# A change to a kernel

A Trainium2 kernel in raw Bass. Each change is traced through the code before it is run; then its result is given, and at the end why.

## The inputs

The reference program's inputs, by name, type and shape:

~~~text
L0_attn_a_x: float32 [8, 1024, 256]
L0_attn_a_in_proj_w: float32 [1024, 256]
L0_attn_a_in_proj_b: float32 [1024]
L0_attn_a_conv_w: float32 [512, 1, 4]
L0_attn_a_conv_b: float32 [512]
L0_attn_a_x_proj_w: float32 [32, 512]
L0_attn_a_x_proj_b: float32 [32]
L0_attn_a_dt_proj_w: float32 [512, 512]
L0_attn_a_dt_proj_b: float32 [512]
L0_attn_a_A_log: float32 [512, 16]
L0_attn_a_D_param: float32 [512]
L0_attn_a_out_proj_w: float32 [256, 512]
L0_attn_a_out_proj_b: float32 [256]
L0_attn_a_norm_alpha: float32 [256]
L0_attn_a_norm_bias: float32 [256]
L0_attn_a_in_norm_alpha: float32 [256]
L0_attn_a_in_norm_bias: float32 [256]
L0_attn_b_Wq: float32 [256, 256]
L0_attn_b_bq: float32 [256]
L0_attn_b_Wk: float32 [256, 256]
L0_attn_b_bk: float32 [256]
L0_attn_b_Wv: float32 [256, 256]
L0_attn_b_bv: float32 [256]
L0_attn_b_Wo: float32 [256, 256]
L0_attn_b_bo: float32 [256]
L0_ffn_router_w: float32 [16, 256]
L0_ffn_router_b: float32 [16]
L0_ffn_expert_w: float32 [16, 256, 256]
~~~

## The kernel

This version passes the check below. Parts that the changes do not touch are left out, as marked.

~~~python
import math
from contextlib import ExitStack
import concourse.bass as bass
from concourse import mybir
NB, L, D = 8, 1024, 256
E, N, TAPS = 512, 16, 4
P = 128
NT = L // P
NTILES = NB * NT
KD, EB = D // P, E // P
CH = 16
NC = P // CH
SL = CH + 1
ST = EB * N
HT = P // 2
HC = NC // 2
QT = P // 4
QC = NC // 4
RB = 32
X, TOPK = 16, 6
ROUTER = 15
DECAYS = (0, 6, 13, 19, 30, 37, 50, 64, 64)
AHEAD = 64
def build(nc, dram, out):
    f32, bf16 = mybir.dt.float32, mybir.dt.bfloat16
    ALU, ACT, AX = mybir.AluOpType, mybir.ActivationFunctionType, mybir.AxisListType
    ctx = ExitStack()
    with ctx:
        def sb(name, shape, dt=f32):
            return ctx.enter_context(nc.sbuf_tensor(name, shape, dt))
        def sig(name):
            return ctx.enter_context(nc.semaphore(name))
        w_in = sb("w_in", [P, KD, 2 * E])
        w_dt = sb("w_dt", [P, EB, E])
        w_xp = sb("w_xp", [P, EB, RB])
        w_out = sb("w_out", [P, EB, D])
        w_r = sb("w_r", [P, KD, X])
        w_x = sb("w_x", [P, KD, X * D])
        ident = sb("ident", [P, P])
        b_in = sb("b_in", [P, 2 * EB])
        cw = sb("cw", [P, EB, TAPS])
        cb = sb("cb", [P, EB])
        b_dt = sb("b_dt", [P, EB])
        dpar = sb("dpar", [P, EB])
        aneg = sb("aneg", [P, ST])
        b_xp = sb("b_xp", [RB, 1])
        ga_in = sb("ga_in", [P, KD])
        be_in = sb("be_in", [P, KD])
        ob_row = sb("ob_row", [P, D])
        ga_row = sb("ga_row", [P, D])
        be_row = sb("be_row", [P, D])
        bo_row, hmask = ob_row, be_row[:, 0:P]
        rb_row = sb("rb_row", [P, X])
        b_qkv = sb("b_qkv", [P, 3, KD])
        resident = [(aneg, "A_log"), (ident, "ident"), (cw, "cw"), (dpar, "dpar"), (b_in, "b_in"), (cb, "cb"),
                    (b_dt, "b_dt"), (b_xp, "b_xp"), (ga_in, "ga_in"), (be_in, "be_in"),
                    (w_in, "w_in"), (w_xp, "w_xp"), (w_dt, "w_dt")]
        rows = [(w_out, "w_out"), (ob_row, "ob_row"), (ga_row, "ga_row"), (be_row, "be_row"), (rb_row, "rb_row"),
                (w_r, "w_r"), (w_x, "w_x"), (b_qkv, "b_qkv")]
        c_eps6 = sb("c_eps6", [P, 1])
        zr = [sb(f"zr{k}", [P, ST, P]) for k in range(2)]
        hb = [sb(f"hb{k}", [P, ST, SL]) for k in range(2)]
        prod = [sb(f"prod{k}", [P, N, EB, QT]) for k in range(2)]
        bbc = [sb(f"bbc{k}", [P, N, HT]) for k in range(2)]
        cbc = [sb(f"cbc{k}", [P, N, HT]) for k in range(2)]
        xt = [sb(f"xt{k}", [P, D]) for k in range(2)]
        x1b = [sb(f"x1b{k}", [P, D]) for k in range(2)]
        xn = sb("xn", [P, D])
        xnT = sb("xnT", [P, KD, P])
        xin = sb("xin", [P, EB, P + TAPS - 1])
        sg = sb("sg", [P, EB, P])
        yg = sg
        sz = [sb(f"sz{k}", [P, EB, P]) for k in range(2)]
        xcv = [sb(f"xcv{k}", [P, EB, P]) for k in range(2)]
# ... lines 75 to 85 left out
        r1b = [sb(f"r1b{k}", [P, 1]) for k in range(2)]
        carry = sb("carry", [P, NT // 2])
        sc = sb("sc", [P, 16])
        sq = sb("sq", [P, ST])
# ... lines 90 to 107 left out
        AW = KD * L
        def half_major(h, n):
            return big[h][:, n * AW:(n + 1) * AW].rearrange("p (j l) -> p j l", j=KD)
# ... lines 111 to 116 left out
        TG = 512
        NG = L // TG
        def rows_of(bufs, t):
            per = bufs[0].shape[1] * bufs[0].shape[2] // D
            return bufs[t // per][:].rearrange("p a b -> p (a b)")[:, (t % per) * D:(t % per + 1) * D]
        def x_rows(n):
            return rows_of((hb, sz + u)[n // NT % 2], n % NT)
        def x3_rows(n):
            return rows_of((bbc, cbc)[n // NT % 2], n % NT)
        F0, F1, YP, G0, G1 = (ctx.enter_context(nc.psum_tensor(f"ps{k}", [P, 512], f32)) for k in range(5))
        trio = ctx.enter_context(nc.psum_tensor("ps_dA", [P, 3 * 512], f32))
        BC, M1, M0 = (trio[:, b * 512:(b + 1) * 512] for b in range(3))
        dA = trio[:, 0:ST * SL]
        dA3 = dA.rearrange("p (a s) -> p a s", s=SL)
        nf = trio[:, ST * SL + 16:ST * SL + 16 + EB]
        G = (G0, G1)
        G4 = (G0, G1, F0, F1)
        XP = 512 - P
        QUAD = (BC, YP, F0, F1)
        s_w2 = sig("s_w2")
        s_w, s_setup, s_aexp, s_zero = sig("s_w"), sig("s_setup"), sig("s_aexp"), sig("s_zero")
        s_settle, s_passed = sig("s_settle"), sig("s_passed")
        dve_m = ("st1", "mv1", "vp", "den", "sx1", "nx", "keep", "xib", "zb", "xcc", "bcv", "dtb", "scan", "nr",
                 "st0", "hs", "yg", "o1", "o2", "st3", "mv3", "vc3", "se3", "r3", "o3", "o4")
        act_m = ("xn", "carry", "lnp", "r1", "qs", "xnTs", "ez", "lz", "ss", "ex", "lx", "sx", "edt", "ldt", "zr", "dA", "sq", "nl",
                 "ne", "ln3", "sd3")
        pool_m = ("sz", "xcv", "u", "bt", "prodp", "x1")
        pe_m = ("xnT", "xi", "z", "conv", "bc", "dtp", "y", "op")
        sp_m = ("x", "xr", "bcd", "bb0", "bb1", "cc0", "cc1")
        dve_x = ("st", "mv", "nmm", "lgb", "nm", "router", "ac")
        act_x = ("ln", "rs", "nmr", "xn", "xTs", "ex")
        pe_x = ("xT", "lg", "mm")
        sp_x = ("o_even", "o_odd")
        dve_a = ("st", "mv", "xn", "qk1", "qk2", "hm", "cv", "qs", "ks", "s1", "s2", "hn", "cw", "cs", "cc", "mx", "nm",
                 "rs", "rl", "v", "kvm", "og", "x2", "x3")
        act_a = ("ln", "rn", "xTs", "pjs", "l1", "r1", "l2", "r2", "sa", "e", "kvs")
        pe_a = ("xT", "pj", "cv0", "si", "so", "cw0", "ci", "co", "kvT", "kv0", "om", "om2")
        sp_a = ("x_even", "x_odd")
        A = {n: sig("a_" + n) for n in dve_a + act_a + pe_a + sp_a}
        s_wa, s_wc = sig("s_wa"), sig("s_wc")
        M = {n: sig("m_" + n) for n in dve_m + act_m + pool_m + pe_m + sp_m}
        R = {n: sig("x_" + n) for n in dve_x + act_x + pe_x + sp_x}
        R["o"] = (R["o_even"], R["o_odd"])
        A["x"] = (A["x_even"], A["x_odd"])
        def head_start(eng, *groups):
            for d, names in groups:
                for n in names:
                    eng.sem_inc(d[n], AHEAD)
        def tile_of(t, b, r):
            return t[bass.ds(b, 1), bass.ds(r * P, P), :].rearrange("a p d -> p (a d)")
        def flat_tile(t, i):
            v = t.rearrange("b (t p) d -> (b t) p d", p=P)
            return v[bass.ds(i, 1), :, :].rearrange("a p d -> p (a d)")
        def pipeline(eng, step, first=4):
            edge = {-3: "L", -2: "LF", -1: "LFG", 0: "LFGS", 1: "LFGSB", 2: "LFGSBX", NTILES - 3: "FGSBXY",
                    NTILES - 2: "GSBXY", NTILES - 1: "SBXY", NTILES: "BXY", NTILES + 1: "XY", NTILES + 2: "Y"}
            for i in range(-3, first):
                step(i, i % 2, edge.get(i, "LFGSBXY"))
            with eng.Fori(first // 2, NTILES // 2 - 2) as j:
                for k in range(2):
                    step(j * 2 + k, k, "LFGSBXY")
            for i in range(NTILES - 4, NTILES + 2):
                step(i, i % 2, edge.get(i, "LFGSBXY"))
        def min_tiles(n, stages):
            return n if "G" in stages else NTILES
        def products_done(eng, i, c):
            eng.wait_ge(M["prodp"], AHEAD + i * NC + c + 1)
        def merged(slot):
            for b in range(NB + 1):
                for t in range(NT):
                    for p in range(X // 2):
                        slot(b, t, p)
        LATE = (12, 15, 19, 22, 27, 28, 31, 32)
        F2 = (F0, YP)
        def norm_bank(n):
            return (F2 if n < NT else (F0, F1))[n % 2]
        def routed(b, t):
            n = (b - 1) * NT + t + 1
            return n if 0 <= n < NTILES else None
        def flat(t):
            return t[:].rearrange("p a b -> p (a b)")
        def chunk_product(c):
            t0, tq = (c % HC) * CH, (c % QC) * CH
            return (prod[(c // QC) % 2][:].rearrange("p n e t -> p e n t")[:, :, :, tq:tq + CH],
                    hb[c % 2][:].rearrange("p (e n) s -> p e n s", e=EB)[:, :, :, 1:SL],
                    cbc[c // HC][:, :, t0:t0 + CH].rearrange("p (e n) s -> p e n s", e=1).broadcast_to([P, EB, N, CH]))
        block = ctx.enter_context(nc.Block())
        x2d, bcd = dram["x2d"], dram["bcd"]
        @block.sync
        def _(sp):
            for t, n in resident:
                sp.dma_start(t[:], dram[n]).then_inc(s_w, 16)
            head_start(sp, (M, sp_m), (R, sp_x), (A, sp_a))
            def passed():
                sp.sem_inc(s_passed, 1)
            def spread_rows(k, w, h):
                return bcd[k, h, w].partition_broadcast(P)
            def step(i, k, stages):
                if "S" in stages:
                    sp.wait_ge(M["bt"], AHEAD + i * NC)
                    sp.dma_start(bbc[1][:], spread_rows(k, 0, 1)).then_inc(M["bb1"], 16)
                if "B" in stages:
                    sp.wait_ge(M["x1"], AHEAD + i - 1)
                    sp.dma_start(xt[1][:], flat_tile(dram["x"], i - 1)).then_inc(M["xr"], 16)
                if "S" in stages:
                    products_done(sp, i - 1, NC - 1)
                    sp.dma_start(cbc[1][:], spread_rows(k, 1, 1)).then_inc(M["cc1"], 16)
                if "L" in stages:
                    sp.wait_ge(M["xn"], AHEAD + i + 3)
                    sp.dma_start(xt[0][:], flat_tile(dram["x"], i + 3)).then_inc(M["x"], 16)
                if "G" in stages:
                    sp.wait_ge(M["bcv"], AHEAD + i + 2)
                    sp.dma_start(bcd[1 - k].rearrange("h w n t -> (w n) h t"),
                                 bcv[:].rearrange("r (h t) -> r h t", h=2)).then_inc(M["bcd"], 16)
                    sp.wait_ge(M["bcd"], AHEAD + (i + 2) * 16)
                    passed()
                    sp.wait_ge(M["bt"], AHEAD + i * NC + HC)
                    sp.dma_start(bbc[0][:], spread_rows(1 - k, 0, 0)).then_inc(M["bb0"], 16)
                    products_done(sp, i, HC - 1)
                    sp.dma_start(cbc[0][:], spread_rows(1 - k, 1, 0)).then_inc(M["cc0"], 16)
                if isinstance(i, int) and i == NTILES:
                    first_batch()
                if "Y" in stages:
                    sp.wait_ge(R["ac"], AHEAD + (i - 2) * (X + 1))
                    sp.dma_start(flat_tile(x2d, i - 3), macc[1 - k][:]).then_inc(R["o"][1 - k], 16)
            def batch(b):
                for n in range(b * NT, (b + 1) * NT):
                    sp.dma_start(x_rows(n), flat_tile(x2d, n)).then_inc(A["x"][b % 2], 16)
            def first_batch():
                products_done(sp, NTILES - 1, NC - 1)
# ... lines 247 to 249 left out
                sp.wait_ge(M["y"], AHEAD + NTILES * 4)
                sp.dma_start(w_a, dram["w_qkvo"]).then_inc(s_wa, 16)
                sp.wait_ge(M["o4"], AHEAD + NTILES)
                sp.dma_start(bo_row[:], dram["bo_row"]).then_inc(s_wc, 16)
                sp.dma_start(hmask, dram["hmask"]).then_inc(s_wc, 16)
            pipeline(sp, step)
            step(NTILES + 2, 0, "Y")
            for k in range(2):
                sp.wait_ge(R["o"][k], AHEAD + NTILES // 2 * 16)
            for b in range(NB + 1):
# ... lines 260 to 262 left out
                for n in range(max(b - 1, 0) * NT, b * NT):
                    sp.wait_ge(R["ac"], AHEAD + (n + NTILES + 1) * (X + 1))
                    sp.dma_start(flat_tile(out, n), macc[n % 2][:]).then_inc(R["o"][n % 2], 16)
            for k in range(2):
                sp.wait_ge(R["o"][k], AHEAD + NTILES * 16)
        @block.gpsimd
        def _(g):
            head_start(g, (M, pool_m))
            TT = nc.gpsimd.tensor_tensor
            def product(i, k, c):
                g.wait_ge(M["hs"], AHEAD + i * NC + c + 1)
                g.wait_ge(M["cc0" if c < HC else "cc1"], AHEAD + (i + 1) * 16)
                g.wait_ge(M["y"], AHEAD + i * 4 + c // QC - 1)
                dst, states, cc = chunk_product(c)
                TT(dst, states, cc, ALU.mult).then_inc(M["prodp"], 1)
            def inputs(i, k, c):
                g.wait_ge(M["u"], AHEAD + i + 1)
                g.wait_ge(M["bb0" if c < HC else "bb1"], AHEAD + (i + 1) * 16)
                products_done(g, i if c >= 2 else i - 1, (c - 2) % NC)
                t0, half = c * CH, c // HC
                TT(hb[c % 2][:].rearrange("p (e n) s -> p e n s", e=EB)[:, :, :, 1:SL],
                   u[k][:, :, t0:t0 + CH].rearrange("p e (n s) -> p e n s", n=1).broadcast_to([P, EB, N, CH]),
                   bbc[half][:, :, t0 - half * HT:t0 - half * HT + CH].rearrange("p (e n) s -> p e n s", e=1)
                   .broadcast_to([P, EB, N, CH]), ALU.mult).then_inc(M["bt"], 1)
            def extra(i, k, c, stages):
# ... lines 288 to 298 left out
                if c == 7 and "B" in stages:
                    g.wait_ge(M["o4"], AHEAD + i)
                    g.wait_ge(R["ac"], AHEAD + (i - 3) * (X + 1) + 1)
                    TT(x1b[1 - k][:], oo[:], xt[1][:], ALU.add).then_inc(M["x1"], 1)
            def step(i, k, stages):
                for c in range(NC):
                    if c == 0 and "B" in stages:
                        product(i - 1, 1 - k, NC - 1)
                    if c > 0 and "S" in stages:
                        product(i, k, c - 1)
                    if c < NC - 1 and "S" in stages:
                        inputs(i, k, c + 1)
                    extra(i, k, c, stages)
                if "G" in stages:
                    inputs(i + 1, 1 - k, 0)
            g.wait_ge(s_w, 16 * len(resident))
            pipeline(g, step)
        @block.scalar
        def _(a):
            act = nc.scalar.activation
            nc.scalar.preload_act_table_set("natural_log_exp_and_others")
            head_start(a, (M, act_m), (R, act_x), (A, act_a))
            a.wait_ge(s_w, 16 * len(resident))
            for t, n in rows:
                a.dma_start(t[:], dram[n]).then_inc(s_w2, 16)
            a.wait_ge(s_setup, 1)
            act(aneg[:], aneg[:], ACT.Exp).then_inc(s_aexp, 1)
            a.wait_ge(s_setup, 2)
            def decays(i, k, lo, hi):
                if lo == 0:
                    a.wait_ge(M["ldt"], AHEAD + i + 1)
                    a.wait_ge(M["dA"], AHEAD + (i - 1) * NC)
                for s in range(lo, hi):
                    last = act(zr[k][:, s, :], dt[:, s // N, :], ACT.Relu, bias=10.0, scale=aneg[:, s:s + 1])
                if hi == ST:
                    last.then_inc(M["zr"], 1)
            def exponentials(i, k, c):
                if c == 0:
                    a.wait_ge(M["zr"], AHEAD + i + 1)
                a.wait_ge(M["scan"], AHEAD + i * NC + c)
                act(dA3[:, :, 1:SL], zr[k][:, :, c * CH:(c + 1) * CH], ACT.Exp, bias=-10.0).then_inc(M["dA"], 1)
            def squares(i, c):
                q = i * NC + c
                a.wait_ge(M["scan"], AHEAD + q + 1)
                act(sq[:], hb[c % 2][:, :, CH:SL].rearrange("p a b -> p (a b)"), ACT.Square).then_inc(M["sq"], 1)
            def norms(i, c):
                q = i * NC + c
                a.wait_ge(M["nr"], AHEAD + q + 1)
                act(nrl[:], nrs[:], ACT.Ln, bias=1e-12).then_inc(M["nl"], 1)
                a.wait_ge(M["nl"], AHEAD + q + 1)
                a.wait_ge(M["hs"], AHEAD + q)
                act(nf, nrl[:], ACT.Exp, scale=-0.5, bias=math.log(10.0)).then_inc(M["ne"], 1)
            def route_norm(n):
                a.wait_ge(R["mv"], AHEAD + n + 1)
                act(ms[:, 0:1], mmv[:, 1:2], ACT.Ln, bias=1e-5).then_inc(R["ln"], 1)
                a.wait_ge(R["ln"], AHEAD + n + 1)
                act(ms[:, 1:2], ms[:, 0:1], ACT.Exp, scale=-0.5).then_inc(R["rs"], 1)
                a.wait_ge(R["nmm"], AHEAD + n + 1)
                a.wait_ge(R["rs"], AHEAD + n + 1)
                act(ms[:, 14:15], ms[:, 13:14], ACT.Identity, scale=ms[:, 1:2]).then_inc(R["nmr"], 1)
            def route_norm2(n, x):
                a.wait_ge(R["nmr"], AHEAD + n + 1)
                a.wait_ge(R["xT"], AHEAD + n)
                act(mxn[:], x, ACT.Identity, bias=ms[:, 14:15], scale=ms[:, 1:2]).then_inc(R["xn"], 1)
            def route_copy(n, k, bank):
                a.wait_ge(R["xT"], AHEAD + n + 1)
                a.wait_ge(R["mm"], AHEAD + (n - 1) * 8)
                act(flat(mxT[k]), bank[:, 0:D], ACT.Copy).then_inc(R["xTs"], 1)
            def route_init(n, k, x, stored):
                a.wait_ge(R["router"], AHEAD + n * ROUTER + 11)
                stored()
                a.wait_ge(R["ac"], AHEAD + n * (X + 1))
                act(macc[k][:], x, ACT.Identity, bias=ms[:, 12:13]).then_inc(R["ac"], 1)
            def route_exp(n):
                a.wait_ge(R["nm"], AHEAD + n + 1)
                act(ex[:, 0:X], lgt[:], ACT.Exp, bias=ms[:, 2:3], accum_out=ms[:, 3:4]).then_inc(R["ex"], 1)
            table = ["ln"]
            def ln_exp():
                if table[0] != "ln":
                    nc.scalar.preload_act_table_set("natural_log_exp_and_others")
                table[0] = "ln"
            def sigmoid(o, x, **kw):
                table[0] = "sigmoid"
                return act(o, x, ACT.Sigmoid, **kw)
            def norm_scale(n):
                k = n % 2
                ln_exp()
                a.wait_ge(A["mv"], AHEAD + n + 1)
                act(sc[:, 2 * k:2 * k + 1], mv[:, k, 1:2], ACT.Ln, bias=1e-5).then_inc(A["ln"], 1)
                a.wait_ge(A["ln"], AHEAD + n + 1)
                act(sc[:, 2 * k + 1:2 * k + 2], sc[:, 2 * k:2 * k + 1], ACT.Exp, scale=-0.5).then_inc(A["rn"], 1)
            def norm_copy(n):
                t = n % NT
                a.wait_ge(A["xT"], AHEAD + n + 1)
                act(xTa[:, :, t * P:(t + 1) * P], norm_bank(n)[:, 0:D].rearrange("p (j l) -> p j l", j=KD),
                    ACT.Copy).then_inc(A["xTs"], 1)
            def step(i, k, stages):
                L_, F, G_, S_, B, X_ = (n in stages for n in "LFGSBX")
                kept = None
                if k == 0:
                    kept = (NT // 2 - 1 if (i + 2) % NT == 0 else 0) if isinstance(i, int) else i // 2 % (NT // 2)
                for c in range(NC):
                    if isinstance(i, int) and i == NTILES + 1:
                        norm_scale(c)
                        if c > 0:
                            norm_copy(c - 1)
                    if c == 0 and F:
                        a.wait_ge(M["nx"], AHEAD + i + 3)
                        a.wait_ge(M["xnT"], AHEAD + i + 2)
                        act(xn[:], xt[0][:], ACT.Identity, bias=sc[:, 13:14], scale=sc[:, 7:8]).then_inc(M["xn"], 1)
                    if c == 1 and X_:
                        route_norm2(i - 2, x1b[k][:])
# ... lines 411 to 415 left out
                    if S_:
                        squares(i, c)
                    if S_ and c < NC - 1:
                        exponentials(i, k, c + 1)
                    elif G_ and c == NC - 1:
                        exponentials(i + 1, 1 - k, 0)
                    if S_:
                        norms(i, c)
                    if c == 0 and X_:
                        route_norm(i - 2)
                    if c == 0 and F:
                        a.wait_ge(M["xnT"], AHEAD + i + 3)
                        a.wait_ge(M["z"], AHEAD + i + 2)
                        for j in range(KD):
                            act(xnT[:, j, :], F0[:, j * P:(j + 1) * P], ACT.Identity, bias=be_in[:, j:j + 1],
                                scale=ga_in[:, j:j + 1]).then_inc(M["xnTs"], 1)
                    if c == 1:
                        if F:
                            a.wait_ge(M["conv"], AHEAD + i + 2)
                            history, ends = xin[:, :, 0:TAPS - 1], xin[:, :, P:]
                            if kept is None:
                                act(history, ends, ACT.Copy).then_inc(M["carry"], 1)
                            else:
                                act(history, ends, ACT.Identity, scale=carry[:, bass.ds(kept, 1)]).then_inc(M["carry"], 1)
                        if X_:
                            route_copy(i - 2, k, F1)
                    if c == 2 and G_:
                        a.wait_ge(M["zb"], AHEAD + i + 2)
                        a.wait_ge(M["xcv"], AHEAD + i + 2)
                        a.wait_ge(M["op"], AHEAD + (i if B else 0))
                        act(sg[:], zt[:], ACT.Exp, scale=-1.0).then_inc(M["ez"], 1)
                        a.wait_ge(M["ez"], AHEAD + i + 2)
                        act(sg[:], sg[:], ACT.Ln, bias=1.0).then_inc(M["lz"], 1)
                        a.wait_ge(M["lz"], AHEAD + i + 2)
                        act(sg[:], sg[:], ACT.Exp, scale=-1.0).then_inc(M["ss"], 1)
# ... lines 451 to 460 left out
                    if c == 7:
                        if F:
                            a.wait_ge(M["dtb"], AHEAD + (i + 3) * EB)
                            for e in range(EB):
                                last = act(dtt[:, e, :], dtt[:, e, :], ACT.Exp, bias=b_dt[:, e:e + 1])
                            last.then_inc(M["edt"], 1)
                            a.wait_ge(M["edt"], AHEAD + i + 3)
                            a.wait_ge(M["u"], AHEAD + (i + 2 if G_ else 0))
                            act(dt[:], dtt[:], ACT.Ln, bias=1.0).then_inc(M["ldt"], 1)
                        if X_:
                            route_init(i - 2, k, x1b[k][:], lambda: a.wait_ge(R["o"][k], AHEAD + (i - 2 - k) * 8))
                    if G_ and DECAYS[c] < DECAYS[c + 1]:
                        decays(i + 1, 1 - k, DECAYS[c], DECAYS[c + 1])
                    if c == 4 and F:
                        a.wait_ge(M["xcc"], AHEAD + i + 3)
                        a.wait_ge(M["sz"], AHEAD + (i + 2 if G_ else 0))
                        act(sg[:], xcv[k][:], ACT.Exp, scale=-1.0).then_inc(M["ex"], 1)
                        a.wait_ge(M["ex"], AHEAD + i + 3)
                        act(sg[:], sg[:], ACT.Ln, bias=1.0).then_inc(M["lx"], 1)
                        a.wait_ge(M["lx"], AHEAD + i + 3)
                        act(sg[:], sg[:], ACT.Exp, scale=-1.0).then_inc(M["sx"], 1)
            pipeline(a, step, first=6)
            a.wait_ge(s_w2, 16 * len(rows))
            def group(m):
                return m // NG, slice(m % NG * TG, (m % NG + 1) * TG)
            def log_of(b, m, dst, mmd, done, c0):
                j, g = group(m)
                a.wait_ge(A["cv"], AHEAD + b + 1)
                a.wait_ge(A[mmd], AHEAD + b * 4 + m + 1)
                ln_exp()
                act(dst[:, j, g], QUAD[m][:], ACT.Ln, bias=ac[:, c0 + j:c0 + j + 1]).then_inc(A[done], 1)
            def reciprocal_of(b, m, dst, ready, done):
                j, g = group(m)
                a.wait_ge(A[ready], AHEAD + b * 4 + m + 1)
                ln_exp()
                act(dst[:, j, g], dst[:, j, g], ACT.Exp, scale=-1.0).then_inc(A[done], 1)
            def attend(b, s):
                if s < 12:
                    w, (j, g) = s // 4, group(s % 4)
# ... lines 500 to 546 left out
                        route_norm2(r, x)
                    if p == 3:
                        route_copy(r, k, M0)
                    if p == 5:
                        ln_exp()
                        route_exp(r)
                if b < NB and s != 56:
                    attend(b, s)
                if n is not None and p == 7:
                    route_init(r, k, x, lambda: a.wait_ge(R["o"][k], AHEAD + (r - k) * 8))
            norm_copy(NT - 1)
            merged(slot)
        @block.tensor
        def _(pe):
            mm = nc.tensor.matmul
            head_start(pe, (M, pe_m), (R, pe_x), (A, pe_a))
            pe.wait_ge(s_w, 16 * len(resident))
            pe.wait_ge(s_zero, 3)
            def sum_states(i, h):
                products_done(pe, i, (h + 1) * QC - 1)
                for n in range(N):
                    last = mm(YP[:, h * P:(h + 1) * P], ident[:],
                              prod[h % 2][:, n, :, :].rearrange("p e t -> p (e t)"), start=False, stop=(h == 3 and n == N - 1))
                last.then_inc(M["y"], 1)
            def route(n, k, bank):
                pe.wait_ge(R["xn"], AHEAD + n + 1)
                pe.wait_ge(R["lgb"], AHEAD + n)
                for j in range(KD):
                    last = nc.tensor.transpose(bank[:, j * P:(j + 1) * P], mxn[:, j * P:(j + 1) * P], ident[:])
                last.then_inc(R["xT"], 1)
            def logits(n, k, bank):
                pe.wait_ge(R["xTs"], AHEAD + n + 1)
                for j in range(KD):
                    last = mm(bank[:, D:D + X], mxT[k][:, j, :], w_r[:, j, :], start=(j == 0), stop=(j == KD - 1))
                last.then_inc(R["lg"], 1)
            def experts_mm(n, k, lo, hi, banks=G, fresh=False):
                for p in range(lo, hi):
                    r = p - len(banks) + (0 if p >= len(banks) else X // 2)
                    if fresh and p < len(banks):
                        pe.wait_ge(R["ac"], AHEAD + n * (X + 1))
                    else:
                        pe.wait_ge(R["ac"], AHEAD + n * (X + 1) + 2 * r + 3 - (0 if p >= len(banks) else X + 1))
                    for j in range(KD):
                        last = mm(banks[p % len(banks)][:], mxT[k][:, j, :], w_x[:, j, p * 512:(p + 1) * 512],
                                  start=(j == 0), stop=(j == KD - 1))
                    last.then_inc(R["mm"], 1)
            def skip(i, k):
                for e in range(EB):
                    mm(YP[:].rearrange("p (h e t) -> p e h t", h=4, e=EB)[:, e, :, :], ddp[:, e, :],
                       xcv[k][:, e, :].rearrange("p (h t) -> p h t", h=4), start=(e == 0), stop=False)
            def transposes(n):
                pe.wait_ge(A["xn"], AHEAD + n + 1)
                pe.wait_ge(A["xTs"], AHEAD + n - 1)
                for j in range(KD):
                    last = nc.tensor.transpose(norm_bank(n)[:, j * P:(j + 1) * P], xn[:, j * P:(j + 1) * P], ident[:])
                last.then_inc(A["xT"], 1)
            def step(i, k, stages):
                F, S_, B, X_, Y = (n in stages for n in "FSBXY")
                if isinstance(i, int) and i == 1:
                    pe.wait_ge(s_w2, 16 * len(rows))
                for c in range(NC):
                    if c < 7 and Y:
                        experts_mm(i - 3, 1 - k, c + 1, c + 2)
                    if isinstance(i, int) and i == NTILES + 1 and c > 0:
                        if c == 1:
                            pe.wait_ge(M["dtb"], AHEAD + NTILES * EB)
                            pe.wait_ge(M["o2"], AHEAD + NTILES)
                        transposes(c - 1)
                    if c == 0 and F:
                        pe.wait_ge(M["xn"], AHEAD + i + 3)
                        pe.wait_ge(M["dtb"], AHEAD + (i + 2) * EB)
                        for j in range(KD):
                            last = nc.tensor.transpose(F0[:, j * P:(j + 1) * P], xn[:, j * P:(j + 1) * P], ident[:])
                        last.then_inc(M["xnT"], 1)
                    if c == 0 and B:
                        sum_states(i - 1, 3)
                    if c == 1:
                        if X_:
                            pe.wait_ge(M["bcv"], AHEAD + min_tiles(i + 2, stages))
                            route(i - 2, k, F1)
                        if F:
                            pe.wait_ge(M["xnTs"], AHEAD + (i + 3) * KD)
                            for m in range(EB):
                                for j in range(KD):
                                    last = mm(F0[:, m * P:(m + 1) * P], w_in[:, j, m * P:(m + 1) * P],
                                              xnT[:, j, :], start=(j == 0), stop=(j == KD - 1))
                            last.then_inc(M["xi"], 1)
                    if c == 2:
                        if B:
                            pe.wait_ge(M["yg"], AHEAD + i)
                            for e in range(EB):
                                last = mm(YP[:, 0:D], yg[:, e, :], w_out[:, e, :], start=(e == 0), stop=(e == EB - 1))
                            last.then_inc(M["op"], 1)
                        if X_:
                            logits(i - 2, k, F1)
                    if c == 3 and S_:
                        pe.wait_ge(M["o2"], AHEAD + (i if B else 0))
                        pe.wait_ge(M["xcv"], AHEAD + i + 1)
                        skip(i, k)
                        sum_states(i, 0)
                    if c == 4 and F:
                        pe.wait_ge(M["xib"], AHEAD + i + 3)
                        for e in range(EB):
                            for t in range(TAPS):
                                last = mm(F0[:, e * P:(e + 1) * P], dcw[:, e * TAPS + t, :], xin[:, e, t:t + P],
                                          start=(t == 0), stop=(t == TAPS - 1))
                        last.then_inc(M["conv"], 1)
                        if X_:
                            pe.wait_ge(R["lgb"], AHEAD + i - 1)
                        pe.wait_ge(M["bcv"], AHEAD + i + 2)
                        for m in range(EB):
                            for j in range(KD):
                                last = mm(F1[:, m * P:(m + 1) * P], w_in[:, j, (EB + m) * P:(EB + m + 1) * P],
                                          xnT[:, j, :], start=(j == 0), stop=(j == KD - 1))
                        last.then_inc(M["z"], 1)
                    if c == 5 and S_:
                        sum_states(i, 1)
                    if c == 6 and F:
                        pe.wait_ge(M["xcv"], AHEAD + i + 3)
                        pe.wait_ge(M["zb"], AHEAD + i + 3)
                        for e in range(EB):
                            last = mm(F1[0:RB, XP:XP + P], w_xp[:, e, :], xcv[k][:, e, :], start=(e == 0),
                                      stop=(e == EB - 1))
                        last.then_inc(M["bc"], 1)
                        pe.wait_ge(M["xcc"], AHEAD + i + 3)
                        for m in range(EB):
                            for e in range(EB):
                                last = mm(F0[:, m * P:(m + 1) * P], w_dt[:, e, m * P:(m + 1) * P], xcv[k][:, e, :],
                                          start=(e == 0), stop=(e == EB - 1))
                        last.then_inc(M["dtp"], 1)
                    if c == 7:
                        if X_ and not (isinstance(i, int) and i == NTILES + 1):
                            experts_mm(i - 2, k, 0, 1)
                        if S_:
                            sum_states(i, 2)
            pipeline(pe, step)
            pe.wait_ge(s_wa, 16)
            def by_group(ms_, lhs, src, done, before):
                for m in ms_:
                    j, g = m // NG, m % NG
                    before(m)
                    mm(QUAD[m][:], lhs[j], src[:, j, g * TG:(g + 1) * TG], start=True, stop=True).then_inc(A[done], 1)
            def columns_of(first, done):
                for m in range(4):
                    last = mm(M1[:, m:m + 1], mats[:, first + m, :], c_eps6[:], start=True, stop=True)
                last.then_inc(A[done], 1)
            def attend(b, s):
# ... lines 694 to 775 left out
        def _(v):
            V = nc.vector
            TT, TS, STT = V.tensor_tensor, V.tensor_scalar, V.scalar_tensor_tensor
# ... lines 779 to 781 left out
            V.memset(dA3[:, :, 0:1], 0.0).then_inc(s_setup, 1)
            v.wait_ge(s_w, 16 * len(resident))
            v.wait_ge(s_aexp, 1)
            TS(aneg[:], aneg[:], -1.0, None, ALU.mult).then_inc(s_setup, 1)
            def settle():
                v.sem_inc(s_settle, 1)
            def bias4(t):
                return t.rearrange("p (e t) -> p e t", t=1).broadcast_to([P, EB, P])
            def bank4(t):
                return t[:].rearrange("p (e t) -> p e t", e=EB)
            def scan(i, k, c):
                q = i * NC + c
                cur = hb[c % 2]
                v.wait_ge(M["dA"], AHEAD + q + 1)
                v.wait_ge(M["bt"], AHEAD + q + 1)
                v.wait_ge(M["st0"], AHEAD + q)
                states = cur[:].rearrange("p a b -> p (a b)")
                V.tensor_tensor_scan(states, dA, states, 0.0, ALU.mult,
                                     ALU.add).then_inc(M["scan"], 1)
            def reduce(i, c):
                q = i * NC + c
                v.wait_ge(M["sq"], AHEAD + q + 1)
                v.wait_ge(M["nl"], AHEAD + q)
                V.tensor_reduce(nrs[:], sq[:].rearrange("p (e n) -> p e n", e=EB), AX.X, ALU.add).then_inc(M["nr"], 1)
            def bound(i, c, top=1.0):
                q = i * NC + c
                cur, nxt = hb[c % 2], hb[(c + 1) % 2]
                v.wait_ge(M["ne"], AHEAD + q + 1)
                last = cur[:, :, CH:SL].rearrange("p (e n) s -> p e (n s)", e=EB)
                factor = nf.rearrange("p (e t) -> p e t", t=1).broadcast_to([P, EB, N])
                STT(nxt[:, :, 0:1].rearrange("p (e n) s -> p e (n s)", e=EB), factor, top, last, ALU.min, ALU.mult)\
                    .then_inc(M["st0"], 1)
                STT(last, factor, 1.0, last, ALU.min, ALU.mult).then_inc(M["hs"], 1)
            def route_norm1(n, x):
                V.bn_stats(mst[:], x).then_inc(R["st"], 1)
                v.wait_ge(R["st"], AHEAD + n + 1)
                settle()
                V.bn_aggr(mmv[:], mst[:]).then_inc(R["mv"], 1)
                v.wait_ge(R["mv"], AHEAD + n + 1)
                v.wait_ge(R["nmr"], AHEAD + n)
                TS(ms[:, 13:14], mmv[:, 0:1], -1.0, None, ALU.mult).then_inc(R["nmm"], 1)
            def route_logits(n, bank):
                v.wait_ge(R["lg"], AHEAD + n + 1)
                TT(lgt[:], bank[:, D:D + X], rb_row[:], ALU.add).then_inc(R["lgb"], 1)
            def route_scores(n):
                v.wait_ge(R["lgb"], AHEAD + n + 1)
                settle()
                V.max(mx8[:], lgt[:]).then_inc(R["router"], 1)
                v.wait_ge(R["router"], AHEAD + n * ROUTER + 1)
                TS(ms[:, 2:3], mx8[:, 0:1], -1.0, None, ALU.mult).then_inc(R["nm"], 1)
            def route_step(n, step):
                if step == 0:
                    v.wait_ge(R["ex"], AHEAD + n + 1)
                    V.reciprocal(ms[:, 4:5], ms[:, 3:4]).then_inc(R["router"], 1)
                elif step == 1:
                    settle()
                    V.max(t8[:], ex[:, 0:X]).then_inc(R["router"], 1)
                elif step == 2:
                    v.wait_ge(R["router"], AHEAD + n * ROUTER + 3)
                    V.memset(t8[:, TOPK:8], -1.0).then_inc(R["router"], 1)
                elif step == 3:
                    V.tensor_reduce(ms[:, 5:6], t8[:, 0:TOPK], AX.X, ALU.add).then_inc(R["router"], 1)
                elif step == 4:
                    v.wait_ge(R["router"], AHEAD + n * ROUTER + 4)
                    settle()
                    V.match_replace(rest[:], t8[:], ex[:], 0.0).then_inc(R["router"], 1)
                elif step == 5:
                    v.wait_ge(R["router"], AHEAD + n * ROUTER + 5)
                    TS(ms[:, 6:7], ms[:, 5:6], ms[:, 4:5], 1e-10, ALU.mult, ALU.add).then_inc(R["router"], 1)
                elif step == 6:
                    v.wait_ge(R["router"], AHEAD + n * ROUTER + 7)
                    V.reciprocal(ms[:, 7:8], ms[:, 6:7]).then_inc(R["router"], 1)
                elif step == 7:
                    v.wait_ge(R["router"], AHEAD + n * ROUTER + 8)
                    TS(ms[:, 8:9], ms[:, 5:6], ms[:, 4:5], ms[:, 7:8], ALU.mult, ALU.mult).then_inc(R["router"], 1)
                elif step == 8:
                    v.wait_ge(R["router"], AHEAD + n * ROUTER + 9)
                    TS(ms[:, 9:10], ms[:, 8:9], 1e-10, None, ALU.max).then_inc(R["router"], 1)
                    TS(ms[:, 12:13], ms[:, 8:9], 1e-10, None, ALU.mult).then_inc(R["router"], 1)
                elif step == 9:
                    v.wait_ge(R["router"], AHEAD + n * ROUTER + 10)
                    V.reciprocal(ms[:, 10:11], ms[:, 9:10]).then_inc(R["router"], 1)
                elif step == 10:
                    v.wait_ge(R["router"], AHEAD + n * ROUTER + 12)
                    TS(ms[:, 11:12], ms[:, 4:5], ms[:, 7:8], ms[:, 10:11], ALU.mult, ALU.mult).then_inc(R["router"], 1)
            def route_gate(n, k):
                v.wait_ge(R["router"], AHEAD + n * ROUTER + 6)
                TT(selp[:], ex[:, 0:X], rest[:, 0:X], ALU.subtract).then_inc(R["router"], 1)
                v.wait_ge(R["router"], AHEAD + n * ROUTER + 14)
                TS(gate[k][:], selp[:], ms[:, 11:12], None, ALU.mult).then_inc(R["router"], 1)
            def expert_sums(n, k, lo, hi, banks=G):
                if lo == 0:
                    v.wait_ge(R["router"], AHEAD + (n + 1) * ROUTER)
                for e in range(lo, hi):
                    v.wait_ge(R["mm"], AHEAD + n * 8 + e // 2 + 1)
                    v.wait_ge(R["ac"], AHEAD + n * (X + 1) + 1 + e)
                    STT(macc[k][:], banks[(e // 2) % len(banks)][:, (e % 2) * D:(e % 2 + 1) * D], gate[k][:, e:e + 1], macc[k][:],
                        ALU.mult, ALU.add).then_inc(R["ac"], 1)
            def columns(first, last):
                return ac[:, first:last]
            def sums(n):
                k = n % 2
                v.wait_ge(A["x"][n // NT % 2], AHEAD + (n // NT // 2 + 1) * NT * 16)
                V.bn_stats(st[:, k, :], x_rows(n)).then_inc(A["st"], 1)
            def moments(n):
                k = n % 2
                v.wait_ge(A["st"], AHEAD + n + 1)
                settle()
                V.bn_aggr(mv[:, k, :], st[:, k, :]).then_inc(A["mv"], 1)
            def norm(n):
                k = n % 2
                v.wait_ge(A["rn"], AHEAD + n + 1)
                v.wait_ge(A["xT"], AHEAD + n)
                TS(xn[:], x_rows(n), mv[:, k, 0:1], sc[:, 2 * k + 1:2 * k + 2], ALU.subtract, ALU.mult).then_inc(A["xn"], 1)
            def step(i, k, stages):
                L_, F, G_, S_, B, X_, Y = (n in stages for n in "LFGSBXY")
                if isinstance(i, int):
                    fresh = (NT // 2 - 1 if (i + 1) % NT == 0 else 0) if k == 1 else None
                else:
                    fresh = i // 2 % (NT // 2) if k == 1 else None
                if isinstance(i, int) and i == 1:
                    v.wait_ge(s_w2, 16 * len(rows))
                def expert(c):
                    if Y:
                        expert_sums(i - 3, 1 - k, 2 * c, 2 * c + 2)
                def router(lo, hi):
                    if X_:
                        for s in range(lo, hi):
                            route_step(i - 2, s)
                def start(c):
                    if S_:
                        scan(i, k, c)
                    expert(c)
                    if isinstance(i, int) and i == NTILES + 1:
                        sums(c)
                        moments(c)
                        if c > 0:
                            norm(c - 1)
                def halfway(c):
                    if S_:
                        reduce(i, c)
                def end(c):
                    if S_:
                        bound(i, c, 1.0 if c < NC - 1 or fresh is None else carry[:, bass.ds(fresh, 1)])
                start(0)
                if G_:
                    v.wait_ge(M["bc"], AHEAD + i + 2)
                    v.wait_ge(M["bcd"], AHEAD + (i + 1) * 16)
                    TS(bcv[:], F1[0:RB, XP:XP + P], b_xp[:], None, ALU.add).then_inc(M["bcv"], 1)
                halfway(0)
                if X_:
                    v.wait_ge(M["x1"], AHEAD + i - 1)
                    route_norm1(i - 2, x1b[k][:])
                if B:
                    v.wait_ge(M["xr"], AHEAD + i * 16)
                    v.wait_ge(M["x1"], AHEAD + i - 1)
                    STT(oo[:], xt[1][:], r1b[1 - k][:], ob_row[:], ALU.mult, ALU.add).then_inc(M["o1"], 1)
                end(0)
                start(1)
# ... lines 941 to 971 left out
                if F:
                    v.wait_ge(M["xi"], AHEAD + i + 3)
                    v.wait_ge(M["carry"], AHEAD + i + 3)
                    TT(xin[:, :, TAPS - 1:], bank4(F0), bias4(b_in[:, 0:EB]), ALU.add).then_inc(M["xib"], 1)
                if B:
                    v.wait_ge(M["se3"], AHEAD + i)
# ... lines 978 to 1006 left out
                if L_:
                    v.wait_ge(M["x"], AHEAD + (i + 4) * 16)
                    V.bn_stats(st[:, 0, :], xt[0][:]).then_inc(M["st1"], 1)
                end(5)
                start(6)
# ... lines 1012 to 1024 left out
                if L_:
                    v.wait_ge(M["qs"], AHEAD + i + 4)
                    TS(sc[:, 6:7], sc[:, 4:5], 1e-6, sc[:, 5:6], ALU.mult, ALU.add).then_inc(M["den"], 1)
                    v.wait_ge(M["den"], AHEAD + i + 4)
                    v.wait_ge(M["xn"], AHEAD + i + 3)
                    V.reciprocal(sc[:, 7:8], sc[:, 6:7]).then_inc(M["sx1"], 1)
                    v.wait_ge(M["sx1"], AHEAD + i + 4)
                    TS(sc[:, 13:14], mv[:, 0, 0:1], sc[:, 7:8], -1.0, ALU.mult, ALU.mult).then_inc(M["nx"], 1)
                start(7)
                router(9, 10)
                halfway(7)
                if F:
                    v.wait_ge(M["dtp"], AHEAD + i + 3)
                    v.wait_ge(M["ldt"], AHEAD + (i + 2 if G_ else 0))
                    for e in range(EB):
                        TS(dtt[:, e, :], F0[:, e * P:(e + 1) * P], dt_hi[:, e:e + 1], dt_lo[:, e:e + 1], ALU.min, ALU.max)\
                            .then_inc(M["dtb"], 1)
                router(10, 11)
                if X_:
                    route_gate(i - 2, k)
                end(7)
            for dst, w in ((dcw, cw[:].rearrange("p e t -> p (e t)")), (ddp, dpar[:])):
                for m in range(dst.shape[1]):
                    last = TS(dst[:, m, :], ident[:], w[:, m:m + 1], None, ALU.mult)
                last.then_inc(s_zero, 1)
            for bound_of, x in ((dt_hi, 10.0), (dt_lo, 1e-4)):
                TS(bound_of[:], b_dt[:], -1.0, math.log(math.expm1(x)), ALU.mult, ALU.add)
            V.memset(hb[0][:, :, 0:1], 0.0)
            V.memset(xin[:], 0.0)
            V.memset(carry[:, 0:NT // 2 - 1], 1.0)
            V.memset(carry[:, NT // 2 - 1:], 0.0).then_inc(s_zero, 1)
            v.wait_ge(s_zero, 3)
            pipeline(v, step)
            def group(m):
                return m // NG, slice(m % NG * TG, (m % NG + 1) * TG)
            def head_masks(b, first, order, done):
                for m, c in enumerate(order):
                    TS(mats[:, first + m, :], hmask, columns(c, c + 1), None, ALU.mult).then_inc(A[done], 1)
            def weighted(b, ms_, src, dst, ready, done, c0):
                for m in ms_:
                    j, g = group(m)
                    v.wait_ge(A[ready], AHEAD + b * 4 + m + 1)
                    STT(dst[:, j, g], src[:, j, g], 1.0, dst[:, j, g], ALU.mult, ALU.mult,
                        accum_out=columns(c0 + m, c0 + m + 1)).then_inc(A[done], 1)
            def attend(b, s):
                if s == 9:
                    v.wait_ge(A["pjs"], AHEAD + b * 12 + 8)
                    V.tensor_reduce(columns(8, 12), columns(0, 8).rearrange("p (a g) -> p a g", g=NG), AX.X, ALU.add)\
# ... lines 1073 to 1172 left out
def _param(a, blocks):
    import numpy as np
    return np.ascontiguousarray(a.reshape(blocks, P, -1).transpose(1, 0, 2))
def layout(i):
# ... lines 1177 to 1182 left out
    return {
        "x": g["attn_a_x"],
        "w_in": _param(g["attn_a_in_proj_w"].T, KD), "w_dt": _param(g["attn_a_dt_proj_w"].T, EB),
        "w_xp": _param(g["attn_a_x_proj_w"].T, EB), "w_out": _param(g["attn_a_out_proj_w"].T, EB),
        "w_r": _param(g["ffn_router_w"].T, KD),
        "w_x": np.ascontiguousarray(xw.reshape(X, KD, P, D).transpose(2, 1, 0, 3)).reshape(P, KD, X * D),
        "ident": np.eye(P, dtype=np.float32), "hmask": hmask,
        "b_in": col(g["attn_a_in_proj_b"]), "cw": _param(g["attn_a_conv_w"].reshape(E, TAPS), EB),
        "cb": col(g["attn_a_conv_b"]), "b_dt": col(g["attn_a_dt_proj_b"]), "dpar": col(g["attn_a_D_param"]),
        "A_log": _param(g["attn_a_A_log"], EB).reshape(P, ST),
        "b_xp": g["attn_a_x_proj_b"].reshape(RB, 1),
        "ga_in": col(g["attn_a_in_norm_alpha"]), "be_in": col(g["attn_a_in_norm_bias"]),
        "ob_row": row(g["attn_a_out_proj_b"]), "ga_row": row(g["attn_a_norm_alpha"]), "be_row": row(g["attn_a_norm_bias"]),
        "bo_row": row(g["attn_b_bo"]), "rb_row": row(g["ffn_router_b"]),
# ... lines 1197 to 1199 left out
def kernel(**inputs):
# ... lines 1201 to 1204 left out
    nc = _bacc.Bacc("TRN2", target_bir_lowering=False, num_devices=1)
    arrays, dram = {}, {}
    for name, a in layout(inputs).items():
        a = _np.ascontiguousarray(a)
        arrays[f"in_{name}"] = a
        dram[name] = nc.dram_tensor(f"in_{name}", a.shape, _mybir.dt.from_np(a.dtype), kind="ExternalInput").ap()
    for name in ("x2d",):
        dram[name] = nc.dram_tensor(name, (NB, L, D), _mybir.dt.float32, kind="Internal").ap()
    dram["bcd"] = nc.dram_tensor("bcd", (2, 2, 2, N, HT), _mybir.dt.float32, kind="Internal").ap()
    out = nc.dram_tensor("out_dram", (NB, L, D), _mybir.dt.float32, kind="ExternalOutput").ap()
    build(nc, dram, out)
    r = _run(nc, [arrays], core_ids=[0])
    return r.results[0]["out_dram"]
~~~

## The check

Each version is built for the chip and then run in the instruction-level simulator with its race detector on. The run must end, and the outputs must be finite and agree with the reference within bounds. A version can fail by a data race, a semaphore race, a deadlock, NaN or inf, wrong values, a read of memory that it has not written, or a refusal by the build. The simulator fills memory that was never written with NaN and refuses most reads of bytes that still belong to an earlier tile.

## Change 1, to the kernel above

~~~diff
--- before.py
+++ after.py
@@ -53,8 +53,8 @@
         rb_row = sb("rb_row", [P, X])
         b_qkv = sb("b_qkv", [P, 3, KD])
         resident = [(aneg, "A_log"), (ident, "ident"), (cw, "cw"), (dpar, "dpar"), (b_in, "b_in"), (cb, "cb"),
-                    (b_dt, "b_dt"), (b_xp, "b_xp"), (ga_in, "ga_in"), (be_in, "be_in"),
-                    (w_in, "w_in"), (w_xp, "w_xp"), (w_dt, "w_dt")]
+                    (b_dt, "b_dt"), (b_xp, "b_xp"), (ga_in, "ga_in"), (be_in, "be_in")]
+        heavy = [(w_xp, "w_xp"), (w_dt, "w_dt")]
         rows = [(w_out, "w_out"), (ob_row, "ob_row"), (ga_row, "ga_row"), (be_row, "be_row"), (rb_row, "rb_row"),
                 (w_r, "w_r"), (w_x, "w_x"), (b_qkv, "b_qkv")]
         c_eps6 = sb("c_eps6", [P, 1])
@@ -133,7 +133,7 @@
         G4 = (G0, G1, F0, F1)
         XP = 512 - P
         QUAD = (BC, YP, F0, F1)
-        s_w2 = sig("s_w2")
+        s_w2, s_win, s_heavy = sig("s_w2"), sig("s_win"), sig("s_heavy")
         s_w, s_setup, s_aexp, s_zero = sig("s_w"), sig("s_setup"), sig("s_aexp"), sig("s_zero")
         s_settle, s_passed = sig("s_settle"), sig("s_passed")
         dve_m = ("st1", "mv1", "vp", "den", "sx1", "nx", "keep", "xib", "zb", "xcc", "bcv", "dtb", "scan", "nr",
@@ -168,9 +168,9 @@
             v = t.rearrange("b (t p) d -> (b t) p d", p=P)
             return v[bass.ds(i, 1), :, :].rearrange("a p d -> p (a d)")
         def pipeline(eng, step, first=4):
-            edge = {-3: "L", -2: "LF", -1: "LFG", 0: "LFGS", 1: "LFGSB", 2: "LFGSBX", NTILES - 3: "FGSBXY",
+            edge = {-2: "LF", -1: "LFG", 0: "LFGS", 1: "LFGSB", 2: "LFGSBX", NTILES - 3: "FGSBXY",
                     NTILES - 2: "GSBXY", NTILES - 1: "SBXY", NTILES: "BXY", NTILES + 1: "XY", NTILES + 2: "Y"}
-            for i in range(-3, first):
+            for i in range(-2, first):
                 step(i, i % 2, edge.get(i, "LFGSBXY"))
             with eng.Fori(first // 2, NTILES // 2 - 2) as j:
                 for k in range(2):
@@ -207,6 +207,13 @@
             for t, n in resident:
                 sp.dma_start(t[:], dram[n]).then_inc(s_w, 16)
             head_start(sp, (M, sp_m), (R, sp_x), (A, sp_a))
+            sp.wait_ge(M["xn"], AHEAD)
+            sp.dma_start(xt[0][:], flat_tile(dram["x"], 0)).then_inc(M["x"], 16)
+            sp.dma_start(w_in[:], dram["w_in"]).then_inc(s_win, 16)
+            for t, n in heavy:
+                sp.dma_start(t[:], dram[n]).then_inc(s_heavy, 16)
+            for t, n in rows:
+                sp.dma_start(t[:], dram[n]).then_inc(s_w2, 16)
             def passed():
                 sp.sem_inc(s_passed, 1)
             def spread_rows(k, w, h):
@@ -319,8 +326,6 @@
             nc.scalar.preload_act_table_set("natural_log_exp_and_others")
             head_start(a, (M, act_m), (R, act_x), (A, act_a))
             a.wait_ge(s_w, 16 * len(resident))
-            for t, n in rows:
-                a.dma_start(t[:], dram[n]).then_inc(s_w2, 16)
             a.wait_ge(s_setup, 1)
             act(aneg[:], aneg[:], ACT.Exp).then_inc(s_aexp, 1)
             a.wait_ge(s_setup, 2)
@@ -479,6 +484,7 @@
                         act(sg[:], sg[:], ACT.Ln, bias=1.0).then_inc(M["lx"], 1)
                         a.wait_ge(M["lx"], AHEAD + i + 3)
                         act(sg[:], sg[:], ACT.Exp, scale=-1.0).then_inc(M["sx"], 1)
+            step(-3, 1, "L")
             pipeline(a, step, first=6)
             a.wait_ge(s_w2, 16 * len(rows))
             def group(m):
@@ -561,7 +567,6 @@
             mm = nc.tensor.matmul
             head_start(pe, (M, pe_m), (R, pe_x), (A, pe_a))
             pe.wait_ge(s_w, 16 * len(resident))
-            pe.wait_ge(s_zero, 3)
             def sum_states(i, h):
                 products_done(pe, i, (h + 1) * QC - 1)
                 for n in range(N):
@@ -624,6 +629,8 @@
                         if X_:
                             pe.wait_ge(M["bcv"], AHEAD + min_tiles(i + 2, stages))
                             route(i - 2, k, F1)
+                        if isinstance(i, int) and i == -2:
+                            pe.wait_ge(s_win, 16)
                         if F:
                             pe.wait_ge(M["xnTs"], AHEAD + (i + 3) * KD)
                             for m in range(EB):
@@ -645,6 +652,8 @@
                         skip(i, k)
                         sum_states(i, 0)
                     if c == 4 and F:
+                        if isinstance(i, int) and i == -2:
+                            pe.wait_ge(s_zero, 3)
                         pe.wait_ge(M["xib"], AHEAD + i + 3)
                         for e in range(EB):
                             for t in range(TAPS):
@@ -662,6 +671,8 @@
                     if c == 5 and S_:
                         sum_states(i, 1)
                     if c == 6 and F:
+                        if isinstance(i, int) and i == -2:
+                            pe.wait_ge(s_heavy, 16 * len(heavy))
                         pe.wait_ge(M["xcv"], AHEAD + i + 3)
                         pe.wait_ge(M["zb"], AHEAD + i + 3)
                         for e in range(EB):
@@ -1043,6 +1054,7 @@
                 if X_:
                     route_gate(i - 2, k)
                 end(7)
+            step(-3, 1, "L")
             for dst, w in ((dcw, cw[:].rearrange("p e t -> p (e t)")), (ddp, dpar[:])):
                 for m in range(dst.shape[1]):
                     last = TS(dst[:, m, :], ident[:], w[:, m:m + 1], None, ALU.mult)
~~~

### Trace

1. The hunks in order.
- `resident` loses `w_in`, `w_xp` and `w_dt`. It keeps 10 entries, so every `16 * len(resident)` becomes 160. `heavy` holds `w_xp` and `w_dt`.
- New semaphores `s_win` and `s_heavy`.
- `pipeline` starts at -2 and loses the -3 "L" entry, for every engine.
- SP waits `M["xn"]` at AHEAD, loads tile 0 into `xt[0]`, then loads `w_in` (`s_win`), `heavy` (`s_heavy`) and `rows` (`s_w2`).
- ACT no longer issues `rows`. It gains `step(-3, 1, "L")` before `pipeline`.
- PE loses its opening `pe.wait_ge(s_zero, 3)`. At i = -2 it gains `s_win` at c = 1, `s_zero` at c = 4 and `s_heavy` at c = 6.
- DVE gains `step(-3, 1, "L")` ahead of the `dcw`, `ddp`, `dt_hi`, `dt_lo`, `hb[0]`, `xin` and `carry` setup.

2. Counts on the weights. `s_w` reaches 10 * 16 = 160, which is what all waiters ask for. `s_win` gets 16 and PE asks for 16. `s_heavy` gets 2 * 16 = 32 and PE asks for 32. `s_w2` gets 8 * 16 = 128, as asked. Each wait is for the full total of its semaphore. The Trainium skill states that only the full DMA increment means that all the data landed, and these waits satisfy that.

3. Is any weight read before its new wait? `w_in` is first read by PE at i = -2, c = 1, behind `s_win`; the z matmul at c = 4 comes later on the same engine. `w_xp` and `w_dt` are first read at c = 6, behind `s_heavy`. `rows` keep the `s_w2` waits on PE and DVE at i = 1 and on ACT after its pipeline. The printed readers are covered.

4. Does the x load keep its numbers? Formerly SP at i = -3 waited `M["xn"]` for AHEAD + 0 and loaded tile i + 3 = 0. The explicit lines do just that. DVE in `step(-3, 1, "L")` waits `M["x"]` for AHEAD + (−3 + 4) * 16 = AHEAD + 16, which is met. At i = -2 SP waits `M["xn"]` for AHEAD + 1 before reloading `xt[0]`. ACT raises that after reading `xt[0]`. The slot is safe.

5. Parity and lost steps. −3 % 2 = 1 in Python, so k = 1 matches the old call. PE has no branch for "L", and neither have the printed lines of Pool; `extra` is partly left out. SP's only "L" work is reproduced. ACT and DVE run -3 explicitly, so the L-stage semaphores still get that step's increments once.

6. Could the new order deadlock? DVE at -3 waits for `M["qs"]` at AHEAD + 1 from ACT. ACT reaches its -3 step after `s_setup` 2, and DVE raises both `s_setup` increments before its own -3 step. Some L-stage lines on both engines are left out, but the relative order inside the step is unchanged. DVE then goes on to setup with no new wait on PE. PE at c = 4 waits `s_zero` 3, all three from DVE setup, which needs nothing from PE. No cycle appears.

7. PE's moved `s_zero` wait. Before c = 4 PE reads only `xn`, `ident`, `xnT` and `w_in` at i = -2. `dcw` is first read in the conv matmuls, right after the new wait. `ddp` is read in `skip` at i = 0, later still. That removal closes for PE's own operands.

8. The DVE setup now comes after the -3 step. Who else touches what it writes? `hb[0][:, :, 0:1]` is disjoint from Pool's columns 1 to SL, and `dt_hi` and `dt_lo` are read by DVE. `xin` and `carry` are different: ACT uses both at i = -2, c = 1:
`history, ends = xin[:, :, 0:TAPS - 1], xin[:, :, P:]` and `act(history, ends, ACT.Identity, scale=carry[:, bass.ds(kept, 1)])`.
With i = -2, k = 0 and (i + 2) % 8 = 0, `kept` is 3. So it reads column 3 of `carry`, which `V.memset(carry[:, NT // 2 - 1:], 0.0)` writes, and reads and writes `xin`, which `V.memset(xin[:], 0.0)` writes.

9. What orders ACT after those memsets? Its direct wait is `a.wait_ge(M["conv"], AHEAD + i + 2)` = AHEAD + 0, met by PE's head start alone. Earlier on ACT, at c = 0, stands `a.wait_ge(M["nx"], AHEAD + i + 3)` = AHEAD + 1. Before the change, `nx` came from DVE's -3 step after the memsets and after `v.wait_ge(s_zero, 3)`, so it covered them. Now the same increment is issued before the memsets, and so covers none of them.

10. Does another chain close it? ACT at c = 0 also waits `xnT` for AHEAD + 1. PE raises it after `M["xn"]` (ACT's own) and `M["dtb"]` at AHEAD + 0, a head start value. Formerly PE's opening `s_zero` wait made this a second cover; that wait is now at c = 4, after the transpose. `M["z"]` is waited at AHEAD + 0. Five lines of ACT's step between c = 1 and `squares` are left out; nothing printed shows an `s_zero` wait on ACT. The conv at c = 4 cannot help, since it waits for `xib`, and `xib` waits for `carry` at AHEAD + 1, which is this very ACT instruction.

11. Likely timing. After `nx`, DVE issues 16 `dcw` and 4 `ddp` products, two bounds and an `hb` memset before it reaches `xin`. Meanwhile ACT does one normalisation, waits for two transposes and does two copies. ACT can easily arrive first, reading a `carry` column and `xin` tail never written, with DVE then zeroing `xin` beneath its write. Whichever comes first, the accesses are unordered.

12. Weighing. Weights, x load and counts close. The unordered pair on `xin` and `carry` between DVE and ACT exists on every schedule, so the race detector should report it. NaN from unwritten `carry` depends on the schedule, and the history it taints may be zeroed again by the late memset, so it ranks below. The forecast is a data race.

Verdict before the run: it fails with a data race (chance of passing: 6 in 100).

### Result

The version read memory that it had not written, or went out of bounds.

~~~text
RuntimeError: Attempt to read data for sbuf tensor xin (id: 44) accessed memory that's uninitialized
~~~

## Trying a fix

Steps 8 to 10 found it. The message names `xin`: ACT's `history` copy at i = -2 reads `ends` before DVE's `V.memset(xin[:], 0.0)`. ACT needs `s_zero` at 3 before that copy, which covers `carry` too, while DVE's early -3 step stays.

~~~diff
--- before.py
+++ after.py
@@ -437,4 +437,6 @@
                     if c == 1:
                         if F:
+                            if isinstance(i, int) and i == -2:
+                                a.wait_ge(s_zero, 3)
                             a.wait_ge(M["conv"], AHEAD + i + 2)
                             history, ends = xin[:, :, 0:TAPS - 1], xin[:, :, P:]
~~~

The third `s_zero` increment comes from the last `carry` memset, issued on DVE after the `xin` memset, so both are ordered before ACT's first use. Those DVE lines need nothing further from ACT, so no wait cycle appears, and `s_zero` gets exactly three increments. The remaining risk is another user of setup data in the left-out lines that relied on the old `nx` or PE ordering. The printed users appear covered, so a pass is likely. Chance of passing: 87 in 100.

The patched version passed the check.

The run confirms that `a.wait_ge(s_zero, 3)` closes the fault in this check; the patched version was not run on a chip. It cures the fault. The third increment comes after the `dcw` and `ddp` products too, but the memsets stand behind those products in DVE's order, so the printed code gives up no part of the change. No other printed place needs mending. The forecast's remark on left-out lines stays a guess.

## Why change 1 failed

A wait covers only what its producer issued, or had itself waited for, ahead of the increment. Before the change the memsets stood ahead of DVE's -3 step, so `nx` at AHEAD + 1 covered them for ACT, and PE's opening wait on `s_zero` covered them again through `xnT`.

A chip would be exposed too: the engines synchronise only through semaphores, so stale bytes or a late zeroing could enter the history.

The trace in hindsight. The cause was reached in steps 8 to 11; step 12 went wrong in ranking. It said the unordered pair "exists on every schedule, so the race detector should report it" and put the unwritten read below. It assumed without checking that a race report comes before the check for unwritten memory.

Step 11 already held the better answer: ACT "can easily arrive first, reading a `carry` column and `xin` tail never written". The printed work between `nx` and the `xin` memset, 16 + 4 products, two bounds and one memset, against ACT's one normalisation, two PE transposes and two copies, points to a read of bytes never written, which this simulator refuses at the read. Step 11's guess was the event to put first.

Step 12 also spoke of NaN from unwritten `carry`; the run stopped on `xin`, the input operand, before any value could spread. Step 10's "Five lines" left out is right, but the unwritten read shows that no wait there held ACT back until the memset.

To carry over. When initialising writes move behind a step that raises semaphores, check each other engine's first read or write of those buffers for a wait that still implies the initialising writes. Without one the accesses race; where a reader arrives before bytes are written, expect this simulator's unwritten-read refusal.
